# A change to a kernel

A Trainium2 kernel in raw Bass. Each change is traced through the code before it is run; then its result is given, and at the end why.

## The kernel

This version passes the check below. Parts that the changes do not touch are left out, as marked.

~~~python
from contextlib import ExitStack
import concourse.bass as bass
from concourse import mybir
def wait(eng, sem, value):
    if not isinstance(value, int) or value > 0:
        eng.wait_ge(sem, value)
def wait_alone(eng, sem, value):
    if not isinstance(value, int):
        eng.wait_ge(sem, value)
# ... lines 10 to 31 stand in the diff
    ALU, ACT, AX = mybir.AluOpType, mybir.ActivationFunctionType, mybir.AxisListType
    B, NV, P, F = x.shape
    E = tok_W.shape[0]
    DK = Wk.shape[1]
    HEADS = Wq.shape[1] // DK
    NE, _, HID = W1.shape
    KC = E // P
    HC = HID // P
    NO = NV - 1
    QKV = E + 2 * DK
    EPS = 1e-5
    TINY = 1e-37
    SCALE = DK ** -0.5
# ... lines 45 to 50 left out
    TERMS = 6
    SROWS = TERMS * DK
    MPARTS = 2
    HB = HEADS // 4
# ... lines 55 to 58 left out
    with ctx:
        def sb(name, shape, dt=fp32):
            return ctx.enter_context(nc.sbuf_tensor(name, shape, dt))
        def pair(name, shape, dt=fp32):
            return [sb(f"{name}{k}", shape, dt) for k in range(2)]
        def sem(name):
            return ctx.enter_context(nc.semaphore(name))
        bank = [ctx.enter_context(nc.psum_tensor(f"bank{n}", [P, 512], fp32)) for n in range(4)]
        wide = ctx.enter_context(nc.psum_tensor("wide", [P, 4, 512], fp32))
        ident = sb("ident", [P, P])
        before = sb("before", [P, P], bf16)
# ... lines 70 to 76 left out
        def sbf(name, shape, dt=fp32):
            return front.enter_context(nc.sbuf_tensor(name, shape, dt))
# ... lines 79 to 94 left out
        def low_part(dst, src, hi_part):
            return nc.vector.tensor_tensor(dst, src, hi_part.bitcast(fp32), ALU.subtract)
# ... lines 97 to 106 left out
        def sb1(name, shape, dt=fp32):
            return part1.enter_context(nc.sbuf_tensor(name, shape, dt))
# ... lines 109 to 141 left out
        xn_ps = wide[:, 3, :]
        LAG1 = 3
        with nc.Block() as block:
            @block.sync
            def _(sp):
                for n in range(NV):
                    cols = slice(n * F, (n + 1) * F)
                    sp.dma_start(w_in[:, :, cols], tok_W[:, cols].rearrange("(a p) n -> p a n", p=P)).then_inc(w_loaded[n], 16)
                def step(i, u):
                    if v := visit(i, u, 0, B):
                        b, use, k = v
                        wait(sp, x23_ready, b - 1)
                        wait(sp, squares_done, b - 1)
                        sp.dma_start(xin[k][:, :, :], x[b].rearrange("n s f -> s n f")).then_inc(x_loaded[k], 16)
                    if isinstance(i, int) and (i, u) == (0, 1):
                        sp.dma_start(b1_in[:, :], b1.rearrange("e (c p) -> (e c) p", p=P)).then_inc(b1_loaded, 16)
                run_steps(sp, B, 0, step)
            @block.gpsimd
            def _(gp):
# ... lines 161 to 170 left out
                for dst, src in ((tok_bias[:, :], tok_b), (qkv_bias[:, 0:E], bq), (qkv_bias[:, E:E + DK], bk),
                                 (qkv_bias[:, E + DK:], bv)):
                    gp.dma_start(dst, src.partition_broadcast(P)).then_inc(const_done, 16)
                gp.dma_start(wo_bias[:, :], bo.partition_broadcast(P)).then_inc(wo_bias_in, 16)
                gp.dma_start(gate_bias[:, :], bg.partition_broadcast(P)).then_inc(const_done, 16)
                for dst, src in ((wo_w[:, :, :], Wo), (gate_w[:, :, :], Wg)):
                    gp.dma_start(dst, src.rearrange("(c p) n -> p c n", p=P)).then_inc(const_done, 16)
                gp.wait_ge(wo_bias_in, 16)
                def step(i, u):
                    if v := visit(i, u, 2, B):
                        b, use, k = v
                        wait(gp, stats_ready, b + 1)
                        wait_alone(gp, xn_ready, b)
                        gp.tensor_scalar_add(ln_scale[:, 0:1], mean_var[k][:, 1:2], EPS).then_inc(rstd1_done, 1)
                        wait_alone(gp, rstd1_done, 2 * b + 1)
                        gp.tensor_tensor(ln_scale[:, 0:1], ln_scale[:, 0:1], minus_half[:, 0:1],
                                         ALU.pow).then_inc(rstd1_done, 1)
                        wait_alone(gp, rstd1_done, 2 * b + 2)
                        gp.tensor_scalar(ln_scale[:, 1:2], mean_var[k][:, 0:1], ln_scale[:, 0:1], -1.0,
                                         ALU.mult, ALU.mult).then_inc(shift1_done, 1)
                        wait(gp, shift1_done, b + 1)
                        wait_alone(gp, xnT_ready, b - 1)
                        gp.tensor_scalar(xn[k][:, :], h[k][:, :], ln_scale[:, 0:1], ln_scale[:, 1:2],
                                         ALU.mult, ALU.add).then_inc(xn_ready, 1)
                        gp.tensor_tensor(hb_all[:, b, :], h[k][:, :], wo_bias[:, :], ALU.add).then_inc(hb_done, 1)
                    if v := visit(i, u, 0, B):
                        b, use, k = v
                        wait(gp, squares_done, b + 1)
                        wait(gp, dots_lo_done, NO * (b - 1))
                        wait_alone(gp, h_ready, b - 1)
                        gp.tensor_scalar_max(norms2[k][:, :], norms2[k][:, :], TINY).then_inc(clamped, 1)
                        wait_alone(gp, clamped, b + 1)
                        gp.tensor_tensor(inv_norm[k][:, :], norms2[k][:, :], minus_half[:, :],
                                         ALU.pow).then_inc(inv_norm_ready, 1)
                run_steps(gp, B, LAG1, step)
            @block.tensor
            def _(pe):
                pe.wait_ge(gp_setup, 7)
                for n in range(NV):
                    pe.wait_ge(w_loaded[n], 16)
                    for c in range(KC):
                        for a in range(E // P):
                            last = nc.tensor.transpose(wide[:, n, (c * 2 + a) * P:(c * 2 + a + 1) * P],
                                                       w_in[:, a, n * F + c * P:n * F + (c + 1) * P], ident[:, :])
                    last.then_inc(wT_ready, 1)
                def step(i, u):
                    if v := visit(i, u, 0, B):
                        b, use, k = v
                        pe.wait_ge(x_loaded[k], 16 * use + 16)
                        for half, ps, ready, copied in ((0, x01_ps, x01_ready, x01_lo_done),
                                                        (1, x23_ps, x23_ready, x23_lo_done)):
                            wait(pe, copied, b)
                            for n in range(2):
                                for c in range(KC):
                                    last = nc.tensor.transpose(ps[:, (n * KC + c) * P:(n * KC + c + 1) * P],
                                                               xin[k][:, 2 * half + n, c * P:(c + 1) * P], ident[:, :])
# ... lines 227 to 243 left out
                    if v := visit(i, u, 1, B):
# ... lines 245 to 249 left out
                        for n in range(NO):
                            wait(pe, dots_lo_done, NO * (b - 1) + n + 1)
                            blocks = slice(0, 2 * STRIDE[n] + 1, STRIDE[n])
                            for c in range(KC):
                                last = split_products(wide[:, n, 0:3 * P], xT_hi[k][:, n, c, :], xT_lo[k][:, n, c, :],
# ... lines 255 to 271 left out
                run_steps(pe, B, LAG1, step)
# ... lines 273 to 276 left out
            def _(act):
                for dst, src in ((qkv_w[:, :, 0:E], Wq), (qkv_w[:, :, E:E + DK], Wk), (qkv_w[:, :, E + DK:], Wv)):
                    act.dma_start(dst, src.rearrange("(c p) n -> p c n", p=P)).then_inc(qkv_w_in, 16)
                nc.scalar.preload_act_table(ACT.Square)
                for n in range(NV):
                    act.wait_ge(wT_ready, n + 1)
                    src = wide[:, n, :].rearrange("p (c a s) -> p c a s", c=KC, a=E // P)
                    if n == 0:
                        last = nc.scalar.copy(w0T_hi[:, :, :].rearrange("p c (a s) -> p c a s", s=P), src)
                    else:
                        blocks = slice(STRIDE[n - 1], 2 * STRIDE[n - 1] + 1, STRIDE[n - 1])
                        for k in range(2):
                            last = nc.scalar.copy(moving_hi[k][:, :, blocks, :], src)
                    last.then_inc(wT_hi_done, 1)
                def step(i, u):
                    if v := visit(i, u, 0, B):
# ... lines 293 to 295 left out
                        nc.scalar.copy(moving_hi[k][:, :, 0, :],
                                       x01_ps[:, 0:KC * P].rearrange("p (c s) -> p c s", c=KC))
                        nc.scalar.copy(xT_hi[k][:, 0, :, :],
                                       x01_ps[:, KC * P:2 * KC * P].rearrange("p (c s) -> p c s", c=KC)).then_inc(x01_hi_done, 1)
                        wait(act, x23_ready, b + 1)
                        nc.scalar.copy(xT_hi[k][:, 1:3, :, :],
                                       x23_ps[:, :].rearrange("p (n c s) -> p n c s", n=2, c=KC)).then_inc(x23_hi_done, 1)
                    if v := visit(i, u, 3, B):
# ... lines 304 to 306 left out
                        nc.scalar.copy(xnT_hi[k][:, :, :],
                                       xn_ps[:, 0:KC * P].rearrange("p (c s) -> p c s", c=KC)).then_inc(xnT_hi_done, 1)
                        if isinstance(b, int) and b == 0:
                            act.wait_ge(qkv_w_in, 48)
                            nc.scalar.copy(qkv_w_hi[:, :, :], qkv_w[:, :, :]).then_inc(qkv_w_hi_done, 1)
# ... lines 312 to 319 left out
                    if v := visit(i, u, 1, B):
# ... lines 321 to 323 left out
                        for n in range(NO):
                            wait(act, dots_ready, NO * b + n + 1)
                            nc.scalar.activation(simT_hi[k][:, n, :], wide[:, n, 0:P], ACT.Copy,
                                                 scale=inv_norm[k][:, n + 1:n + 2])
                            nc.scalar.copy(proj_hi[k][:, n, :], wide[:, n, P:3 * P]).then_inc(dots_hi_done, 1)
                run_steps(act, B, LAG1, step)
                nc.scalar.preload_act_table(ACT.Exp)
            @block.vector
            def _(dve):
                for n in range(NV):
                    dve.wait_ge(wT_hi_done, n + 1)
                    src = wide[:, n, :].rearrange("p (c a s) -> p c a s", c=KC, a=E // P)
# ... lines 336 to 343 left out
                def step(i, u):
# ... lines 345 to 377 left out
                    if v := visit(i, u, 1, B):
                        b, use, k = v
                        wait(dve, mix_ready, b - 1)
                        for n in range(NO):
                            wait(dve, dots_hi_done, NO * b + n + 1)
                            nc.vector.scalar_tensor_tensor(out=simT_lo[k][:, n, :], in0=wide[:, n, 0:P],
# ... lines 384 to 386 left out
                            low_part(proj_lo[k][:, n, :], wide[:, n, P:3 * P], proj_hi[k][:, n, :]).then_inc(dots_lo_done, 1)
# ... lines 388 to 394 left out
                        wait(dve, qkv_ready, b + 1)
                        nc.vector.tensor_tensor(qkv_all[:, b, :], xn_ps[:, 0:QKV], qkv_bias[:, :],
                                                ALU.add).then_inc(qkv_stored, 1)
                run_steps(dve, B, LAG1, step)
                dve.wait_ge(wT_ready, NV + 1)
                nc.vector.tensor_copy(b1T[:, :], base_ps[:, 0:NE * HC]).then_inc(wT_copied, 1)
        part1.close()
        part2 = ExitStack()
        def sb2(name, shape, dt=fp32):
            return [part2.enter_context(nc.sbuf_tensor(f"{name}{k}", shape, dt)) for k in range(2)]
        q_parts = sb2("q_parts", [P, HEADS, TERMS, DK], bf16)
        k_parts = sb2("k_parts", [P, TERMS, DK], bf16)
# ... lines 407 to 414 stand in the diff
        probs = sb2("probs", [P, HEADS, P])
        pvT = sb2("pvT", [P, HB, P])
        inv_sum = sb2("inv_sum", [P, HEADS])
        context = sb2("context", [P, HEADS, DK])
        contextT = sb2("contextT", [P, KC, P])
        row = sb2("row", [P, 2, E])
        bn2 = sb2("bn2_", [P, 6])
        mv2 = sb2("mv2_", [P, 2])
        ln2 = sb2("ln2_", [P, 2])
        xn2T = sb2("xn2T", [P, KC, P])
        q1_ready, q_rest_ready, q2_ready = sem("q1_ready"), sem("q_rest_ready"), sem("q2_ready")
        q_ready, k_chain, k_ready, v_ready = sem("q_ready"), sem("k_chain"), sem("k_ready"), sem("v_ready")
        qT_ready, kT_ready, kT_copied = sem("qT_ready"), sem("kT_ready"), sem("kT_copied")
        qT_copied = [sem(f"qT_copied{half}") for half in range(2)]
        max_parts_ready = sem("max_parts_ready")
        s_ready, max_done, sT_ready, exp_done = ([sem(f"{name}{half}") for half in range(2)]
                                                 for name in ("s_ready", "max_done", "sT_ready", "exp_done"))
        max1_done = sem("max1_done")
        maxT_ready, maxT_copied = sem("maxT_ready"), sem("maxT_copied")
        max_rows = [sem(f"max_rows{k}") for k in range(2)]
        pv_ready, pvT_copied, pv_back, inv_sum_ready, context_ready = (
            sem("pv_ready"), sem("pvT_copied"), sem("pv_back"), sem("inv_sum_ready"), sem("context_ready"))
        ctxT_ready, ctxT_copied, attn_ready, h2_ready = sem("ctxT_ready"), sem("ctxT_copied"), sem("attn_ready"), sem("h2_ready")
        bn2_done, stats2_ready, ln2_chain, xn2_ready = sem("bn2_done"), sem("stats2_ready"), sem("ln2_chain"), sem("xn2_ready")
        row_stored = [sem(f"row_stored{k}") for k in range(2)]
        xn2T_ready, xn2T_copied, gate_ready, gate_stored = sem("xn2T_ready"), sem("xn2T_copied"), sem("gate_ready"), sem("gate_stored")
        part2_const = sem("part2_const")
        q_ps = [bank[0][:, :].bitcast(bf16).rearrange("p (h s) -> p h s", s=P),
                bank[3][:, :].bitcast(bf16).rearrange("p (h s) -> p h s", s=P)]
# ... lines 444 to 479 stand in the diff
                        wait(gp, kT_ready, b - 1)
                        wait_alone(gp, k_ready, b - 1)
                        gp.tensor_copy(k_parts[k][:, 1:TERMS:2, :], k3(kb, 3)).then_inc(k_chain, 1)
                        wait_alone(gp, k_chain, 3 * b + 1)
                        gp.tensor_tensor(k_rest[k][:, :], kb, k_parts[k][:, 1, :], ALU.subtract).then_inc(k_chain, 1)
                        wait_alone(gp, k_chain, 3 * b + 2)
                        gp.tensor_copy(k_parts[k][:, 2:TERMS:2, :], k3(k_rest[k][:, :], 2)).then_inc(k_chain, 1)
# ... lines 487 to 497 stand in the diff
                        wait_alone(gp, q_ready, b - 1)
                        gp.tensor_tensor(q_rest[k][:, :, :], qb, q_parts[k][:, :, 0, :], ALU.subtract).then_inc(q_rest_ready, 1)
# ... lines 500 to 506 stand in the diff
                        wait_alone(gp, ln2_chain, 3 * b + 1)
                        gp.tensor_tensor(ln2[k][:, 0:1], ln2[k][:, 0:1], minus_half[:, 0:1],
                                         ALU.pow).then_inc(ln2_chain, 1)
                        wait_alone(gp, ln2_chain, 3 * b + 2)
                        gp.tensor_scalar(ln2[k][:, 1:2], mv2[k][:, 0:1], ln2[k][:, 0:1], -1.0,
                                         ALU.mult, ALU.mult).then_inc(ln2_chain, 1)
# ... lines 513 to 524 stand in the diff
                    for n in range(HH):
# ... lines 526 to 576 stand in the diff
                            last = nc.tensor.transpose(attn_ps[:, c * P:(c + 1) * P],
# ... lines 578 to 584 stand in the diff
                        wait(pe, gate_stored, b - 3)
# ... lines 586 to 599 stand in the diff
                        wait(pe, kT_copied, at_most(b + 5, B))
                        wait(pe, gate_stored, b)
                        for c in range(KC):
# ... lines 603 to 622 stand in the diff
                        wait(pe, v_ready, b + 1)
                        wait(pe, h2_ready, b)
                        for n in range(4):
                            last = nc.tensor.matmul(attn_ps[32 * n:32 * (n + 1), :], v_one[k][:, :],
# ... lines 627 to 633 stand in the diff
                def exp_half(n, b, k):
                    wait(act, sT_ready[n], b + 1)
                    wait(act, pv_ready, b - 1)
                    nc.scalar.activation(probs[k][:, n * HH:(n + 1) * HH, :],
# ... lines 638 to 689 stand in the diff
                    wait(dve, s_ready[half], b + 1)
                    wait(dve, max_parts_ready, b - 1)
                    nc.vector.tensor_reduce(out=neg_max[k][:, half * HH:(half + 1) * HH],
# ... lines 693 to 699 stand in the diff
                        wait(dve, ctxT_ready, b - 1)
                        nc.vector.reciprocal(inv_sum[k][:, :].rearrange("p (j n) -> p j n", j=4),
                                             pv[:, :, :, DK]).then_inc(inv_sum_ready, 1)
                        wait(dve, inv_sum_ready, b + 1)
                        nc.vector.tensor_tensor(context[k][:, :, :].rearrange("p (j n) d -> p j n d", j=4), pv[:, :, :, 0:DK],
# ... lines 705 to 721 stand in the diff
                            dve.wait_ge(row_stored[k], 32 * use)
# ... lines 723 to 742 stand in the diff
                        wait(dve, maxT_ready, b - 1)
                        nc.vector.tensor_copy(max_parts[k][:, 0, :], neg_max[k][:, :]).then_inc(max1_done, 1)
# ... lines 745 to 756 stand in the diff
        w1_hi, w1_lo = pair("w1_hi", [P, KC, HID], fp32r), pair("w1_lo", [P, KC, HID], fp32r)
        w2_in = pair("w2_in", [P, HC, E])
        w2_hi, w2_lo = pair("w2_hi", [P, HC, E], fp32r), pair("w2_lo", [P, HC, E], fp32r)
        b2_rows = pair("b2_rows", [P, E])
        b1_cols = pair("b1_cols", [P, HC])
        gather_ids = [pair(f"gather_ids{m}_", [P, 1], i32) for m in range(SUBS)]
        scatter_ids = [pair(f"scatter_ids{m}_", [P, 1], i32) for m in range(SUBS)]
        weights = pair("weights", [P, SUBS])
        normed = [pair(f"normed{m}_", [P, E]) for m in range(SUBS)]
        residual = [pair(f"residual{m}_", [P, E]) for m in range(SUBS)]
        slotT_hi, slotT_lo = pair("slotT_hi", [P, KC, SLOT_TOKENS], fp32r), pair("slotT_lo", [P, KC, SLOT_TOKENS], fp32r)
# ... lines 768 to 806 left out
        earlier = sb("earlier", [P, NE, B])
# ... lines 808 to 838 left out
        with nc.Block() as block:
            @block.sync
            def _(sp):
                sp.wait_ge(slot_expert_ready, 1)
                def step(i, u):
                    if v := visit(i, u, 0, SLOTS):
                        s, use, k = v
                        e = sp.value_load(slot_expert[0:1, bass.ds(s, 1)], min_val=0, max_val=NE - 1)
                        wait(sp, w1_lo_ready, PAIRS * (s - 1))
                        sp.dma_start(w1_in[k][:, :, :], W1[e].rearrange("(c p) n -> p c n", p=P)).then_inc(w1_loaded[k], 16)
                        wait(sp, w2_lo_ready, W2_PARTS * (s - 1))
                        sp.dma_start(w2_in[k][:, :, :], W2[e].rearrange("(c p) n -> p c n", p=P)).then_inc(w2_loaded[k], 16)
                    if v := visit(i, u, 1, SLOTS):
                        s, use, k = v
                        e = sp.value_load(slot_expert[0:1, bass.ds(s, 1)], min_val=0, max_val=NE - 1)
                        wait(sp, plus_b2_ready, SUBS * (s - 1))
                        sp.dma_start(b2_rows[k][:, :], b2[e].partition_broadcast(P)).then_inc(b2_loaded[k], 16)
                run_steps(sp, SLOTS, 1, step)
            @block.gpsimd
            def _(gp):
                for dst, pattern, base in ((expert_rank[:, :], [[-1, NE]], NE),
# ... lines 860 to 862 left out
                    gp.iota(dst, pattern=pattern, base=base, channel_multiplier=0,
# ... lines 864 to 871 left out
                for g in range(GROUPS):
                    s = slice(g * GB, (g + 1) * GB)
                    gp.wait_ge(at_block_ready, g + 1)
                    for n, value in ((1, weight_hi), (2, weight_lo)):
                        last = gp.tensor_tensor(in_block[:, s, n, :], at_block[:, s, :],
                                                value[:, s].bitcast(fp32).unsqueeze(2).broadcast_to([P, GB, BLOCKS]), ALU.mult)
                    last.then_inc(weights_ready, 1)
                gp.wait_ge(row_table_ready, 1)
                def gather(dst, table, ids_):
                    return gp.indirect_dma_start(out=dst, out_offset=None, in_=table,
                                                 in_offset=bass.IndirectOffsetOnAxis(ap=ids_[:, 0:1], axis=0),
                                                 bounds_check=TOKENS - 1, oob_is_err=False)
                def step(i, u):
                    if v := visit(i, u, 0, SLOTS):
                        s, use, k = v
                        wait_alone(gp, slotT_ready, s - 1)
                        for m in range(SUBS):
                            if not isinstance(use, int) or use > 0:
                                wait_alone(gp, residual_in[m][k], 16 * use)
                            gp.tensor_copy(gather_ids[m][k][:, :], row_id[:, bass.ds(SUBS * s + m, 1)]).then_inc(gather_ids_ready, 1)
                            wait_alone(gp, gather_ids_ready, SUBS * s + m + 1)
                            gather(normed[m][k][:, :], normed_rows, gather_ids[m][k]).then_inc(normed_in[m][k], 16)
                    for m in range(SUBS):
                        if v := visit(i, u, 2, SLOTS):
                            s, use, k = v
                            if not isinstance(use, int) or use > 0:
                                wait_alone(gp, scattered[m][k], 16 * use)
                            gp.tensor_copy(scatter_ids[m][k][:, :], row_id[:, bass.ds(SUBS * s + m, 1)]).then_inc(scatter_ids_ready, 1)
                            wait_alone(gp, finished_ready, SUBS * s + m + 1)
                            wait_alone(gp, scatter_ids_ready, SUBS * s + m + 1)
                            gp.indirect_dma_start(out=out_rows, in_=finished[m][k][:, :], in_offset=None,
                                                  out_offset=bass.IndirectOffsetOnAxis(ap=scatter_ids[m][k][:, 0:1], axis=0),
                                                  bounds_check=TOKENS - 1, oob_is_err=False).then_inc(scattered[m][k], 16)
                        if v := visit(i, u, 0, SLOTS):
                            s, use, k = v
                            wait_alone(gp, finished_ready, SUBS * (s - 2) + m + 1)
                            gather(residual[m][k][:, :], residual_rows, gather_ids[m][k]).then_inc(residual_in[m][k], 16)
                run_steps(gp, SLOTS, LAG3, step)
# ... lines 910 to 913 left out
            def _(pe):
# ... lines 915 to 937 left out
                def step(i, u):
                    if v := visit(i, u, 2, SLOTS):
# ... lines 940 to 942 left out
                        for c in range(HC):
                            if c % 2 == 0:
                                wait(pe, silu_done, PAIRS * (s - 1) + c // 2 + 1)
                            for kc in range(KC):
                                chunk = slice(c * P, (c + 1) * P)
                                last = split_products(wide[:, c // 2, (c % 2) * SLOT_TOKENS:(c % 2 + 1) * SLOT_TOKENS],
# ... lines 949 to 968 left out
                run_steps(pe, SLOTS, LAG3, step)
            @block.scalar
            def _(act):
# ... lines 972 to 974 left out
                def step(i, u):
                    if v := visit(i, u, 2, SLOTS):
                        s, use, k = v
                        wait(act, picks_ready, s + 1)
                        wait(act, hidden_lo_ready, PAIRS * s)
                        wait(act, down_ready, SUBS * (s - 1))
                        for p in range(PAIRS):
                            wait(act, up_ready, PAIRS * s + p + 1)
                            for c in (2 * p, 2 * p + 1):
                                last = nc.scalar.activation(hidden[:, c, :],
                                                            wide[:, p, (c % 2) * SLOT_TOKENS:(c % 2 + 1) * SLOT_TOKENS],
                                                            ACT.Silu, bias=b1_cols[k][:, c:c + 1])
                            last.then_inc(silu_done, 1)
                            wait(act, silu_done, PAIRS * s + p + 1)
                            nc.scalar.copy(hidden_hi[k][:, 2 * p:2 * p + 2, :],
                                           hidden[:, 2 * p:2 * p + 2, :]).then_inc(hidden_hi_ready, 1)
                    if v := visit(i, u, 1, SLOTS):
                        s, use, k = v
                        act.wait_ge(w2_loaded[k], 16 * use + 16)
                        wait(act, down_ready, SUBS * (s - 1))
                        nc.scalar.copy(w2_hi[k][:, :, :], w2_in[k][:, :, :]).then_inc(w2_hi_ready, 1)
                    if v := visit(i, u, 0, SLOTS):
                        s, use, k = v
                        act.wait_ge(w1_loaded[k], 16 * use + 16)
                        wait(act, up_ready, PAIRS * (s - 1))
                        nc.scalar.copy(w1_hi[k][:, :, :], w1_in[k][:, :, :]).then_inc(w1_hi_ready, 1)
                run_steps(act, SLOTS, LAG3, step)
            @block.vector
            def _(dve):
# ... lines 1004 to 1098 left out
                def step(i, u):
# ... lines 1100 to 1143 left out
                run_steps(dve, SLOTS, LAG3, step)
# ... lines 1145 to 1147 left out
def kernel(**inputs):
# ... lines 1149 to 1153 left out
    for name in _INS:
        a = np.ascontiguousarray(inputs[name])
        arrays[f"in_{name}"] = a
        args.append(nc.dram_tensor(f"in_{name}", a.shape, mybir.dt.from_np(a.dtype), kind="ExternalInput").ap())
    batch, _, tokens, _ = arrays["in_x"].shape
    embed = arrays["in_L0_tok_W"].shape[0]
# ... lines 1160 to 1162 left out
~~~

## The check

Each version is built for the chip and then run in the instruction-level simulator with its race detector on. The run must end, and the outputs must be finite and agree with the reference within bounds. A version can fail by a data race, a semaphore race, a deadlock, NaN or inf, wrong values, a read of memory that it has not written, or a refusal by the build. The simulator fills memory that was never written with NaN and refuses most reads of bytes that still belong to an earlier tile.

## Change 1, to the kernel above

~~~diff
--- before.py
+++ after.py
@@ -10,22 +10,22 @@
         eng.nop(nofuse=True)
     elif value > 0:
         eng.wait_ge(sem, value)
-def visit(i, u, lag, count):
-    item, use, buf = 2 * i + (u - lag), i + (u - lag) // 2, (u - lag) % 2
+def visit(i, u, lag, count, unroll=2):
+    item, use, buf = unroll * i + (u - lag), unroll // 2 * i + (u - lag) // 2, (u - lag) % 2
     if isinstance(i, int) and not 0 <= item < count:
         return None
     return item, use, buf
 def at_most(value, limit):
     return min(value, limit) if isinstance(value, int) else value
-def run_steps(eng, count, lag, step):
-    lead = lag + 2 + lag % 2
+def run_steps(eng, count, lag, step, unroll=2):
+    lead = -(-(lag + 2) // unroll) * unroll
     for j in range(lead):
-        step(j // 2, j % 2)
-    with eng.Fori(lead // 2, count // 2) as i:
-        for u in range(2):
+        step(j // unroll, j % unroll)
+    with eng.Fori(lead // unroll, count // unroll) as i:
+        for u in range(unroll):
             step(i, u)
-    for j in range(count // 2 * 2, count + lag):
-        step(j // 2, j % 2)
+    for j in range(count // unroll * unroll, count + lag):
+        step(j // unroll, j % unroll)
 def tower(nc, x, tok_W, tok_b, Wq, bq, Wk, bk, Wv, bv, Wo, bo, Wg, bg, W1, b1, W2, b2, out):
     fp32, bf16, i32 = mybir.dt.float32, mybir.dt.bfloat16, mybir.dt.int32
     fp32r = mybir.dt.float32r
@@ -407,8 +407,10 @@
         q_rest = sb2("q_rest", [P, HEADS, DK])
         k_rest = sb2("k_rest", [P, DK])
         v_one = sb2("v_one", [P, 32])
-        qT = sb2("qT", [SROWS + MPARTS, HEADS, P], bf16)
-        kT = sb2("kT", [SROWS + MPARTS, P], bf16)
+        def sb4(name, shape, dt):
+            return [part2.enter_context(nc.sbuf_tensor(f"{name}{k}", shape, dt)) for k in range(4)]
+        qT = sb4("qT", [SROWS + MPARTS, HEADS, P], bf16)
+        kT = sb4("kT", [SROWS + MPARTS, P], bf16)
         neg_max = sb2("neg_max", [P, HEADS])
         max_parts = sb2("max_parts", [P, MPARTS, HEADS], bf16)
         max_T = sb2("max_T", [MPARTS * HEADS, P], bf16)
@@ -444,36 +446,34 @@
         HH = HEADS // 2
         attn_ps, small_ps = bank[1], bank[2]
         small_bf = small_ps[:, :].bitcast(bf16)
-        LAG2 = 5
+        LAG2, UNROLL2 = 5, 4
         with nc.Block() as block:
             @block.sync
             def _(sp):
                 def step(i, u):
-                    if v := visit(i, u, 2, B):
+                    if v := visit(i, u, 2, B, UNROLL2):
                         b, use, k = v
                         wait_alone(sp, maxT_copied, b + 1)
-                        wait(sp, sT_ready[1], b - 1)
+                        wait_alone(sp, sT_ready[1], b - 3)
                         for m in range(MPARTS):
-                            sp.dma_start(qT[k][SROWS + m:SROWS + m + 1, :, :],
+                            sp.dma_start(qT[(u - 2) % 4][SROWS + m:SROWS + m + 1, :, :],
                                          max_T[k][m * HEADS:(m + 1) * HEADS, :]).then_inc(max_rows[k], 16)
-                    if v := visit(i, u, 4, B):
-                        b, use, k = v
-                        wait(sp, h2_ready, b + 1)
+                    if v := visit(i, u, 4, B, UNROLL2):
+                        b, use, k = v
+                        wait_alone(sp, h2_ready, b + 1)
                         sp.dma_start(residual_rows[bass.ds(b * P, P), :], row[k][:, 1, :]).then_inc(row_stored[k], 16)
-                        wait(sp, xn2_ready, b + 1)
+                        wait_alone(sp, xn2_ready, b + 1)
                         sp.dma_start(normed_rows[bass.ds(b * P, P), :], row[k][:, 0, :]).then_inc(row_stored[k], 16)
-                run_steps(sp, B, LAG2, step)
+                run_steps(sp, B, LAG2, step, UNROLL2)
             @block.gpsimd
             def _(gp):
-                for k in range(2):
-                    gp.memset(kT[k][SROWS:SROWS + MPARTS, :], 1.0).then_inc(part2_const, 1)
-                    gp.wait_ge(part2_const, 3 * k + 1)
-                    gp.memset(v_one[k][:, :], 0.0).then_inc(part2_const, 1)
-                    gp.wait_ge(part2_const, 3 * k + 2)
-                    gp.memset(v_one[k][:, DK:DK + 1], 1.0).then_inc(part2_const, 1)
-                    gp.wait_ge(part2_const, 3 * k + 3)
-                def step(i, u):
-                    if v := visit(i, u, 0, B):
+                for n, (dst, value) in enumerate([(kT[k][SROWS:SROWS + MPARTS, :], 1.0) for k in range(4)]
+                                                 + [(v_one[k][:, :], 0.0) for k in range(2)]
+                                                 + [(v_one[k][:, DK:DK + 1], 1.0) for k in range(2)]):
+                    gp.memset(dst, value).then_inc(part2_const, 1)
+                    gp.wait_ge(part2_const, n + 1)
+                def step(i, u):
+                    if v := visit(i, u, 0, B, UNROLL2):
                         b, use, k = v
                         kb = qkv_all[:, b, E:E + DK]
                         k3 = lambda a, n: a.unsqueeze(1).broadcast_to([P, n, DK])
@@ -487,11 +487,11 @@
                         wait_alone(gp, k_chain, 3 * b + 3)
                         gp.tensor_tensor(k_parts[k][:, 0, :], k_rest[k][:, :], k_parts[k][:, 2, :],
                                          ALU.subtract).then_inc(k_ready, 1)
-                    if v := visit(i, u, 2, B):
+                    if v := visit(i, u, 2, B, UNROLL2):
                         b, use, k = v
                         wait_alone(gp, pv_ready, b - 1)
                         gp.tensor_copy(v_one[k][:, 0:DK], qkv_all[:, b, E + DK:]).then_inc(v_ready, 1)
-                    if v := visit(i, u, 0, B):
+                    if v := visit(i, u, 0, B, UNROLL2):
                         b, use, k = v
                         qb = qkv_all[:, b, 0:E].rearrange("p (h d) -> p h d", d=DK)
                         wait(gp, q1_ready, b + 1)
@@ -500,7 +500,7 @@
                         wait_alone(gp, q2_ready, b + 1)
                         gp.tensor_tensor(q_parts[k][:, :, 5, :], q_rest[k][:, :, :], q_parts[k][:, :, 3, :],
                                          ALU.subtract).then_inc(q_ready, 1)
-                    if v := visit(i, u, 4, B):
+                    if v := visit(i, u, 4, B, UNROLL2):
                         b, use, k = v
                         wait_alone(gp, stats2_ready, b + 1)
                         gp.tensor_scalar_add(ln2[k][:, 0:1], mv2[k][:, 1:2], EPS).then_inc(ln2_chain, 1)
@@ -513,12 +513,12 @@
                         wait_alone(gp, ln2_chain, 3 * b + 3)
                         gp.tensor_scalar(row[k][:, 0, :], row[k][:, 1, :], ln2[k][:, 0:1], ln2[k][:, 1:2],
                                          ALU.mult, ALU.add).then_inc(xn2_ready, 1)
-                run_steps(gp, B, LAG2, step)
+                run_steps(gp, B, LAG2, step, UNROLL2)
                 for k in range(2):
                     gp.wait_ge(row_stored[k], 32 * (B // 2))
             @block.tensor
             def _(pe):
-                pe.wait_ge(part2_const, 6)
+                pe.wait_ge(part2_const, 8)
                 def q_transposes(half, b, k):
                     wait(pe, q_ready, b + 1)
                     wait(pe, qT_copied[half], b)
@@ -526,51 +526,51 @@
                         last = nc.tensor.transpose(q_ps[half][0:SROWS, n, :],
                                                    q_parts[k][:, half * HH + n, :, :].rearrange("p t d -> p (t d)"), identb[:, :])
                     last.then_inc(qT_ready, 1)
-                def scores(half, b, k):
+                def scores(half, b, k4):
                     wait(pe, qT_copied[half], b + 1)
                     wait(pe, kT_copied, b + 1)
                     wait(pe, exp_done[half], b - 1)
                     for n in (2 * half, 2 * half + 1):
                         for hh in range(HB):
-                            last = nc.tensor.matmul(wide[:, n, hh * P:(hh + 1) * P], qT[k][0:SROWS, n * HB + hh, :],
-                                                    kT[k][0:SROWS, :], start=True, stop=True)
+                            last = nc.tensor.matmul(wide[:, n, hh * P:(hh + 1) * P], qT[k4][0:SROWS, n * HB + hh, :],
+                                                    kT[k4][0:SROWS, :], start=True, stop=True)
                     last.then_inc(s_ready[half], 1)
-                def scores_T(half, b, use, k):
+                def scores_T(half, b, use, k, k4):
                     pe.wait_ge(max_rows[k], 16 * MPARTS * (use + 1))
                     wait(pe, max_done[half], at_most(b + 2, B))
                     wait(pe, exp_done[half], b)
                     for n in (2 * half, 2 * half + 1):
-                        last = nc.tensor.matmul(wide[:, n, :], kT[k][:, :],
-                                                qT[k][:, n * HB:(n + 1) * HB, :].rearrange("r h s -> r (h s)"),
+                        last = nc.tensor.matmul(wide[:, n, :], kT[k4][:, :],
+                                                qT[k4][:, n * HB:(n + 1) * HB, :].rearrange("r h s -> r (h s)"),
                                                 start=True, stop=True)
                     last.then_inc(sT_ready[half], 1)
                 def step(i, u):
-                    if v := visit(i, u, 1, B):
+                    if v := visit(i, u, 1, B, UNROLL2):
                         b, use, k = v
                         q_transposes(0, b, k)
-                    if v := visit(i, u, 4, B):
+                    if v := visit(i, u, 4, B, UNROLL2):
                         b, use, k = v
                         wait(pe, pvT_copied, b + 1)
                         for n in range(HB):
                             last = nc.tensor.transpose(attn_ps[:, n * P:(n + 1) * P], pvT[k][:, n, :], ident[:, :])
                         last.then_inc(pv_back, 1)
-                    if v := visit(i, u, 1, B):
+                    if v := visit(i, u, 1, B, UNROLL2):
                         b, use, k = v
                         q_transposes(1, b, k)
-                    if v := visit(i, u, 3, B):
-                        b, use, k = v
-                        scores_T(0, b, use, k)
-                    if v := visit(i, u, 3, B):
-                        b, use, k = v
-                        scores_T(1, b, use, k)
-                    if v := visit(i, u, 1, B):
+                    if v := visit(i, u, 3, B, UNROLL2):
+                        b, use, k = v
+                        scores_T(0, b, use, k, (u - 3) % 4)
+                    if v := visit(i, u, 3, B, UNROLL2):
+                        b, use, k = v
+                        scores_T(1, b, use, k, (u - 3) % 4)
+                    if v := visit(i, u, 1, B, UNROLL2):
                         b, use, k = v
                         wait(pe, k_ready, b + 1)
                         wait(pe, gate_stored, b - 4)
                         wait(pe, maxT_copied, b - 1)
                         nc.tensor.transpose(small_bf[0:SROWS, 0:P], k_parts[k][:, :, :].rearrange("p t d -> p (t d)"),
                                             identb[:, :]).then_inc(kT_ready, 1)
-                    if v := visit(i, u, 4, B):
+                    if v := visit(i, u, 4, B, UNROLL2):
                         b, use, k = v
                         wait(pe, context_ready, b + 1)
                         for c in range(KC):
@@ -578,7 +578,7 @@
                                                        context[k][:, :, :].rearrange("p h d -> p (h d)")[:, c * P:(c + 1) * P],
                                                        ident[:, :])
                         last.then_inc(ctxT_ready, 1)
-                    if v := visit(i, u, 2, B):
+                    if v := visit(i, u, 2, B, UNROLL2):
                         b, use, k = v
                         wait(pe, max_parts_ready, b + 1)
                         wait(pe, kT_copied, at_most(b + 2, B))
@@ -586,14 +586,14 @@
                         nc.tensor.transpose(small_bf[0:MPARTS * HEADS, 0:P],
                                             max_parts[k][:, :, :].rearrange("p m h -> p (m h)"),
                                             identb[:, :]).then_inc(maxT_ready, 1)
-                    if v := visit(i, u, 4, B):
+                    if v := visit(i, u, 4, B, UNROLL2):
                         b, use, k = v
                         wait(pe, ctxT_copied, b + 1)
                         for c in range(KC):
                             last = nc.tensor.matmul(attn_ps[:, 0:E], contextT[k][:, c, :], wo_w[:, c, :],
                                                     start=(c == 0), stop=(c == KC - 1))
                         last.then_inc(attn_ready, 1)
-                    if v := visit(i, u, 5, B):
+                    if v := visit(i, u, 5, B, UNROLL2):
                         b, use, k = v
                         wait(pe, xn2_ready, b + 1)
                         wait(pe, maxT_copied, at_most(b + 4, B))
@@ -603,20 +603,20 @@
                             last = nc.tensor.transpose(small_ps[:, c * P:(c + 1) * P], row[k][:, 0, c * P:(c + 1) * P],
                                                        ident[:, :])
                         last.then_inc(xn2T_ready, 1)
-                    if v := visit(i, u, 1, B):
-                        b, use, k = v
-                        scores(0, b, k)
-                    if v := visit(i, u, 1, B):
-                        b, use, k = v
-                        scores(1, b, k)
-                    if v := visit(i, u, 5, B):
+                    if v := visit(i, u, 1, B, UNROLL2):
+                        b, use, k = v
+                        scores(0, b, (u - 1) % 4)
+                    if v := visit(i, u, 1, B, UNROLL2):
+                        b, use, k = v
+                        scores(1, b, (u - 1) % 4)
+                    if v := visit(i, u, 5, B, UNROLL2):
                         b, use, k = v
                         wait(pe, xn2T_copied, b + 1)
                         for c in range(KC):
                             last = nc.tensor.matmul(small_ps[:, 0:NE], xn2T[k][:, c, :], gate_w[:, c, :],
                                                     start=(c == 0), stop=(c == KC - 1))
                         last.then_inc(gate_ready, 1)
-                    if v := visit(i, u, 3, B):
+                    if v := visit(i, u, 3, B, UNROLL2):
                         b, use, k = v
                         wait(pe, exp_done[0], b + 1)
                         wait(pe, exp_done[1], b + 1)
@@ -627,7 +627,7 @@
                                                     probs[k][:, n * HB:(n + 1) * HB, :].rearrange("p h s -> p (h s)"),
                                                     start=True, stop=True)
                         last.then_inc(pv_ready, 1)
-                run_steps(pe, B, LAG2, step)
+                run_steps(pe, B, LAG2, step, UNROLL2)
             @block.scalar
             def _(act):
                 nc.scalar.preload_act_table(ACT.Exp)
@@ -638,52 +638,52 @@
                                          wide[:, 2 * n:2 * n + 2, :].rearrange("p a (h s) -> p (a h) s", s=P),
                                          ACT.Exp, scale=SCALE).then_inc(exp_done[n], 1)
                 def step(i, u):
-                    if v := visit(i, u, 0, B):
+                    if v := visit(i, u, 0, B, UNROLL2):
                         b, use, k = v
                         wait(act, qT_ready, 2 * (b - 1))
                         nc.scalar.copy(q_parts[k][:, :, 0:3, :],
                                        qkv_all[:, b, 0:E].rearrange("p (h d) -> p h d", d=DK)
                                        .unsqueeze(2).broadcast_to([P, HEADS, 3, DK])).then_inc(q1_ready, 1)
-                    if v := visit(i, u, 3, B):
+                    if v := visit(i, u, 3, B, UNROLL2):
                         b, use, k = v
                         exp_half(0, b, k)
-                    if v := visit(i, u, 1, B):
+                    if v := visit(i, u, 1, B, UNROLL2):
                         b, use, k = v
                         wait(act, qT_ready, 2 * b + 2)
-                        wait(act, sT_ready[1], b - 1)
-                        nc.scalar.copy(qT[k][0:SROWS, HH:HEADS, :], q_ps[1][0:SROWS, :, :]).then_inc(qT_copied[1], 1)
-                    if v := visit(i, u, 4, B):
+                        wait(act, sT_ready[1], b - 3)
+                        nc.scalar.copy(qT[(u - 1) % 4][0:SROWS, HH:HEADS, :], q_ps[1][0:SROWS, :, :]).then_inc(qT_copied[1], 1)
+                    if v := visit(i, u, 4, B, UNROLL2):
                         b, use, k = v
                         wait(act, ctxT_ready, b + 1)
                         wait(act, attn_ready, b - 1)
                         nc.scalar.copy(contextT[k][:, :, :],
                                        attn_ps[:, 0:KC * P].rearrange("p (c s) -> p c s", c=KC)).then_inc(ctxT_copied, 1)
-                    if v := visit(i, u, 2, B):
+                    if v := visit(i, u, 2, B, UNROLL2):
                         b, use, k = v
                         wait(act, maxT_ready, b + 1)
                         if not isinstance(use, int) or use > 0:
                             act.wait_ge(max_rows[k], 16 * MPARTS * use)
                         nc.scalar.copy(max_T[k][:, :], small_bf[0:MPARTS * HEADS, 0:P]).then_inc(maxT_copied, 1)
-                    if v := visit(i, u, 0, B):
+                    if v := visit(i, u, 0, B, UNROLL2):
                         b, use, k = v
                         wait(act, q_rest_ready, b + 1)
                         nc.scalar.copy(q_parts[k][:, :, 3:5, :],
                                        q_rest[k][:, :, :].unsqueeze(2).broadcast_to([P, HEADS, 2, DK])).then_inc(q2_ready, 1)
-                    if v := visit(i, u, 3, B):
+                    if v := visit(i, u, 3, B, UNROLL2):
                         b, use, k = v
                         exp_half(1, b, k)
-                    if v := visit(i, u, 5, B):
+                    if v := visit(i, u, 5, B, UNROLL2):
                         b, use, k = v
                         wait(act, xn2T_ready, b + 1)
                         wait(act, gate_ready, b - 1)
                         nc.scalar.copy(xn2T[k][:, :, :],
                                        small_ps[:, 0:KC * P].rearrange("p (c s) -> p c s", c=KC)).then_inc(xn2T_copied, 1)
-                    if v := visit(i, u, 3, B):
+                    if v := visit(i, u, 3, B, UNROLL2):
                         b, use, k = v
                         wait(act, pv_ready, b + 1)
                         wait(act, pv_back, b - 1)
                         nc.scalar.copy(pvT[k][:, :, :], attn_ps[:, :].rearrange("p (h s) -> p h s", s=P)).then_inc(pvT_copied, 1)
-                run_steps(act, B, LAG2, step)
+                run_steps(act, B, LAG2, step, UNROLL2)
             @block.vector
             def _(dve):
                 def head_max(half, b, k):
@@ -693,7 +693,7 @@
                                             in_=wide[:, 2 * half:2 * half + 2, :].rearrange("p a (h s) -> p (a h) s", s=P),
                                             axis=AX.X, op=ALU.max, negate=True).then_inc(max_done[half], 1)
                 def step(i, u):
-                    if v := visit(i, u, 4, B):
+                    if v := visit(i, u, 4, B, UNROLL2):
                         b, use, k = v
                         pv = attn_ps[:, :].rearrange("p (n j d) -> p j n d", n=HB, j=4)
                         wait(dve, pv_back, b + 1)
@@ -705,17 +705,17 @@
                                                 inv_sum[k][:, :].rearrange("p (j n) -> p j n", j=4)
                                                 .unsqueeze(3).broadcast_to([P, 4, HB, DK]),
                                                 ALU.mult).then_inc(context_ready, 1)
-                    if v := visit(i, u, 1, B):
+                    if v := visit(i, u, 1, B, UNROLL2):
                         b, use, k = v
                         wait(dve, kT_ready, b + 1)
-                        wait(dve, sT_ready[1], b - 1)
-                        nc.vector.tensor_copy(kT[k][0:SROWS, :], small_bf[0:SROWS, 0:P]).then_inc(kT_copied, 1)
-                    if v := visit(i, u, 1, B):
+                        wait(dve, sT_ready[1], b - 3)
+                        nc.vector.tensor_copy(kT[(u - 1) % 4][0:SROWS, :], small_bf[0:SROWS, 0:P]).then_inc(kT_copied, 1)
+                    if v := visit(i, u, 1, B, UNROLL2):
                         b, use, k = v
                         wait(dve, qT_ready, 2 * b + 1)
-                        wait(dve, sT_ready[0], b - 1)
-                        nc.vector.tensor_copy(qT[k][0:SROWS, 0:HH, :], q_ps[0][0:SROWS, :, :]).then_inc(qT_copied[0], 1)
-                    if v := visit(i, u, 4, B):
+                        wait(dve, sT_ready[0], b - 3)
+                        nc.vector.tensor_copy(qT[(u - 1) % 4][0:SROWS, 0:HH, :], q_ps[0][0:SROWS, :, :]).then_inc(qT_copied[0], 1)
+                    if v := visit(i, u, 4, B, UNROLL2):
                         b, use, k = v
                         wait(dve, attn_ready, b + 1)
                         if not isinstance(use, int) or use > 0:
@@ -723,20 +723,20 @@
                         wait(dve, xn2T_ready, b - 1)
                         nc.vector.tensor_tensor(row[k][:, 1, :], attn_ps[:, 0:E], hb_all[:, b, :],
                                                 ALU.add).then_inc(h2_ready, 1)
-                    if v := visit(i, u, 4, B):
+                    if v := visit(i, u, 4, B, UNROLL2):
                         b, use, k = v
                         wait(dve, h2_ready, b + 1)
                         nc.vector.bn_stats(bn2[k][:, :], row[k][:, 1, :]).then_inc(bn2_done, 1)
                         wait(dve, bn2_done, b + 1)
                         wait_alone(dve, xn2_ready, b - 1)
                         nc.vector.bn_aggr(mv2[k][:, :], bn2[k][:, :]).then_inc(stats2_ready, 1)
-                    if v := visit(i, u, 1, B):
+                    if v := visit(i, u, 1, B, UNROLL2):
                         b, use, k = v
                         head_max(0, b, k)
-                    if v := visit(i, u, 1, B):
+                    if v := visit(i, u, 1, B, UNROLL2):
                         b, use, k = v
                         head_max(1, b, k)
-                    if v := visit(i, u, 1, B):
+                    if v := visit(i, u, 1, B, UNROLL2):
                         b, use, k = v
                         wait(dve, max_done[0], b + 1)
                         wait(dve, max_done[1], b + 1)
@@ -745,12 +745,12 @@
                         wait(dve, max1_done, b + 1)
                         nc.vector.tensor_tensor(max_parts[k][:, 1, :], neg_max[k][:, :], max_parts[k][:, 0, :],
                                                 ALU.subtract).then_inc(max_parts_ready, 1)
-                    if v := visit(i, u, 5, B):
+                    if v := visit(i, u, 5, B, UNROLL2):
                         b, use, k = v
                         wait(dve, gate_ready, b + 1)
                         nc.vector.tensor_tensor(logits[:, b, :], small_ps[:, 0:NE], gate_bias[:, :],
                                                 ALU.add).then_inc(gate_stored, 1)
-                run_steps(dve, B, LAG2, step)
+                run_steps(dve, B, LAG2, step, UNROLL2)
         part2.close()
         front.close()
         w1_in = pair("w1_in", [P, KC, HID])
~~~

### Trace

1. The diff, in order.
 - `visit` and `run_steps` gain `unroll=2`: item and use formulas, lead, `Fori` bounds, epilogue start.
 - `qT` and `kT` go from two buffers to four through `sb4`. `LAG2, UNROLL2 = 5, 4`.
 - sync: the `qT` index becomes `(u - 2) % 4`, the `sT_ready[1]` wait becomes b-3, and several waits become `wait_alone`.
 - gpsimd: the memset loop is rewritten, and `part2_const` now ends at 8.
 - tensor: waits for 8; `scores` and `scores_T` index `qT`, `kT` by `k4`.
 - scalar: `qT` half 1 copy, b-3.
 - vector: `kT` copy and `qT` half 0 copy, b-3.
 - Every part 2 visit and `run_steps` call passes `UNROLL2`.

2. Callers left at unroll 2. The old lead was `lag + 2 + lag % 2`: lag 0 gives 2, lag 1 gives 4, lag 3 gives 6. The new `-(-(lag + 2) // 2) * 2` gives 2, 4, 6. `unroll // 2 * i` parses as `(2 // 2) * i`, which is i. The epilogue start `count // 2 * 2` is unchanged, so parts 1 and 3 trace the same steps.

3. Unroll 4, lag 5. The lead is ceil(7/4)*4 = 8, as before. The prologue runs j = 0..7, the loop i = 2 up to B//4, and the epilogue starts at B//4*4. Does any step fall out or double? With B = 16: prologue 0..7, loop 8..15, epilogue 16..20. With B = 18: loop 8..15, epilogue 16..22. Each item occurs once for every lag; the largest loop item is below B.

4. Item, use and buffer. Item is 4i+u-lag, use is 2i+(u-lag)//2, buffer is (u-lag)%2. For i = 2, u = 0, lag 5: item 3, use 2*2-3 = 1, buffer 1; 2*1+1 = 3. For i = 2, u = 3, lag 2: item 9, use 4, buffer 1. For i = 3, u = 1, lag 4: item 9, use 6-2 = 4, buffer 1. The four-way index (u-lag)%4 equals item mod 4: lag 3, u = 0 gives 1, and 4i-3 mod 4 is 1. Every `qT` or `kT` site uses its own visit's lag: 2 on sync, 3 in `scores_T`, 1 in `scores` and in the three copies. So all name slot b%4.

5. Are the loosened waits enough for slot reuse? Slot b%4 last held item b-4. Its last reader is `scores_T` of b-4, whose increment brings `sT_ready[half]` to b-3. The copies wait `sT_ready[1], b - 3`, `sT_ready[0], b - 3`, and the DMA waits `sT_ready[1], b - 3`. For b = 9: at least 6, which is items 0..5, and item 5 is the previous tenant. The half 0 copy writes heads 0..HH-1, which half 0 alone reads as n = 0,1. `kT` is read by both halves and by `scores`; half 1 is issued last, and the Trainium skill's TensorE page states that matmuls complete in program order, so `sT_ready[1]` covers them all. For b = 0..3 the value is at most 0 and the slot is fresh.

6. Did the old b-1 waits protect anything else? `max_T[k]` is guarded separately by `act.wait_ge(max_rows[k], 16 * MPARTS * use)`. `q_ps` is guarded by `wait(pe, qT_copied[half], b)`, and small bank 2 by `kT_copied`, `maxT_copied` and `gate_stored`. The banks of `wide` are guarded by `exp_done` and `max_done`. None of these lines changes its value.

7. `max_rows[k]` remains a pair while `qT` has four slots. Can the DMAs of b+2 bump it while PE still waits for b? The DMA page of the Trainium skill warns that two transfers in flight on one semaphore let a threshold pass early. The chain is as follows: the DMA of b+2 waits for `maxT_copied` b+3; that copy waits for 32*(use+1) on `max_rows[k]`, both DMAs of b in full. So transfers of b and b+2 never overlap. Further, the copy needs `maxT_ready`, a transpose PE issues in step b+4, and PE's own wait for b stood in step b+3. With b = 8, use 4: threshold 160; the DMAs of 10 begin only after 160 is reached and after PE has passed the wait. The race question ends there.

8. Setup memsets. The list has four `kT` entries, two zeros, then two ones columns: eight increments. Each is followed by `gp.wait_ge(part2_const, n + 1)`, so `v_one[k][:, DK:DK + 1]` is overwritten after its zero. `pe.wait_ge(part2_const, 8)` covers all four `kT` tails before `scores_T` reads `kT[k4][:, :]`. Rows below SROWS are copied before `scores` of the same item, through `kT_copied` b+1. The `qT` tail rows come from the DMAs before PE passes `max_rows`. Nothing unwritten is read.

9. `wait_alone` on sync: with a register it issues a wait and a separate nop, with an int a plain wait when positive. The following DMA is behind both in the queue. Order is kept: `h2_ready` before the residual store, `xn2_ready` before the normed store.

10. Deadlock? No threshold is raised; the changed ones drop by 2. Unclamped loop values: `at_most(b + 5, B)` at lag 5 is j, below B; `at_most(b + 2, B)` at lags 2 and 3 is j and j-1. At j = 8 the lowest loop value is lag 5 with `gate_stored` b = 3; lag 1 gives `gate_stored` b-4 = 3. None is negative.

11. `row_stored[k]` is awaited at 32*use with use as in step 4; the final `32 * (B // 2)` matches B/2 items of two DMAs each. It balances.

12. Space. Two more `qT` and `kT` buffers add 2*(HEADS*128*2 + 256) bytes per partition. HEADS, B and the front buffers are in lines left out, so no total can be formed. No new operand kind appears: the memset starts at SROWS as before, and the copies keep their shapes.

13. The riskiest new access is the `qT` tail DMA running ahead of `scores_T`; `wait_alone(sp, sT_ready[1], b - 3)` and the four slots close it, with `max_rows` ordered through `maxT_copied`. The unseen space total and register use in the longer loop leave a small doubt. The forecast is a pass.

Verdict before the run: it passes the check (chance of passing: 90 in 100).

### Result

The version passed the check.

## Why change 1 passed

A near version failed with a data race:

~~~text
RaceCondition: Serialization hazard (Pool instruction with Q7 core 0 writing SBUF partitions 96-111 then Pool instruction with Q7 core 6 writing SBUF partitions 96-111): the earlier instruction is Pool instruction #248 and engine Pool is only synchronized with Pool instructions through #244 when the current instruction issues; two Q7 cores both reading, or both writing, the same 16 SBUF partitions at the same time can corrupt data and hang the Pool engine (seen on trn2 hardware). Make the Pool engine wait for the earlier instruction's completion before it issues the current one.
Earlier instruction:
[cut]
~~~

From that version to this one:

~~~diff
--- before.py
+++ after.py
@@ -468,12 +468,9 @@
             @block.gpsimd
             def _(gp):
-                for k in range(4):
-                    gp.memset(kT[k][SROWS:SROWS + MPARTS, :], 1.0).then_inc(part2_const, 1)
-                for k in range(2):
-                    gp.memset(v_one[k][:, :], 0.0).then_inc(part2_const, 1)
-                gp.wait_ge(part2_const, 6)
-                for k in range(2):
-                    gp.memset(v_one[k][:, DK:DK + 1], 1.0).then_inc(part2_const, 1)
-                gp.wait_ge(part2_const, 8)
+                for n, (dst, value) in enumerate([(kT[k][SROWS:SROWS + MPARTS, :], 1.0) for k in range(4)]
+                                                 + [(v_one[k][:, :], 0.0) for k in range(2)]
+                                                 + [(v_one[k][:, DK:DK + 1], 1.0) for k in range(2)]):
+                    gp.memset(dst, value).then_inc(part2_const, 1)
+                    gp.wait_ge(part2_const, n + 1)
                 def step(i, u):
                     if v := visit(i, u, 0, B, UNROLL2):
~~~

The easiest place to break was the rewritten Pool setup. `kT[k][SROWS:SROWS + MPARTS, :]` starts at a high partition, likely 96, while `v_one[k][:, :]` starts at 0. Q7 cores are counted from the operand's start partition, so core 0 writes the `kT` tail and core 6 writes partitions 96-111 of `v_one`.

The deciding rule comes from the message: two Q7 cores both writing the same 16 partitions at once are a hazard, and the Pool engine must wait for the earlier instruction before it issues the next. The GPSIMD page of the Trainium skill supports it: consecutive Pool instructions are no barrier between cores.

The near version issued four `kT` memsets and then the zero memset of `v_one` with no wait until `gp.wait_ge(part2_const, 6)`. Its message names core 0 then core 6, with Pool synchronized only through #244. Likely #248 is the last `kT` memset and the current instruction the first `v_one` zero.

Here `gp.wait_ge(part2_const, n + 1)` follows every memset, as the removed loop also waited after each of its own. The four-slot reuse holds because the `b - 3` waits on `sT_ready` cover item b-4, the previous tenant of slot b%4.

On a chip. No chip run of this version is shown, and a pass in the simulator leaves that open.

The trace in hindsight. The forecast was right. Steps 5 and 7 soundly close the slot reuse and the shared `max_rows`. Step 8 quoted the deciding line but used it only for the zero-then-one order of `v_one` and for the count of eight; the clash of Q7 cores between `kT` and `v_one` was not raised, so the main risk closed without being seen.

Step 10 is false twice. "No threshold is raised": `pe.wait_ge(part2_const, ...)` rises from 6 to 8, met by eight increments. "the lowest loop value is lag 5 with `gate_stored` b = 3": `wait(act, gate_ready, b - 1)` at b = 3 gives 2, still not negative.

Step 12 is wrong that HEADS and B are in lines left out: `B, NV, P, F = x.shape` and `HEADS = Wq.shape[1] // DK` are printed, while the shapes behind them and the buffers of `front` are not shown. The result settles its space doubt and step 13's register doubt for the build.

To carry over. When Pool setup writes are regrouped, check each pair whose operands start at different partitions: if two Q7 cores can write the same 16 partitions, a wait that covers the earlier instruction's completion or an explicit drain must stand between them.
